# A change to a kernel

A Trainium2 kernel in raw Bass. Each change is traced through the code before it is run; then its result is given, and at the end why.

## The kernel

This version passes the check below. Parts that the changes do not touch are left out, as marked.

~~~python
from contextlib import ExitStack
import concourse.bass as bass
import numpy as np
from concourse import mybir
F32 = mybir.dt.float32
BF16 = mybir.dt.bfloat16
I32 = mybir.dt.int32
ALU = mybir.AluOpType
ACT = mybir.ActivationFunctionType
AX = mybir.AxisListType
P = 128
B, C, IMG = 8, 5, 128
PATCH = 8
GRID = IMG // PATCH
D = 256
NP_ = GRID * GRID
NTOK = NP_ + 1
ROWS = B * NTOK
HEADS, HD = 16, 16
E, F = 8, 1024
KC = D // P
NFEAT = C * PATCH * PATCH
FC = 64
FPART = [P, P, NFEAT - 2 * P]
BANK = 512
TILES = 2 * B
EPS = 1e-5
TEMP = 1.5
SLOTS = (2 * ROWS + E * (P - 1)) // P
# ... lines 30 to 37 stand in the diff
T_QM = T_KM + 32
T_HM = T_QM + 32
# ... lines 40 to 42 left out
def shape_tables():
# ... lines 44 to 48 left out
    cos = np.cos(ang)[lane % (HD // 2)].astype(np.float32)
    sign = np.where(lane < HD // 2, -1.0, 1.0).astype(np.float32)
    sin = (np.sin(ang)[lane % (HD // 2)] * sign[:, None]).astype(np.float32)
    eye = np.eye(P, dtype=np.float32)
# ... lines 53 to 71 stand in the diff
        tab[:, T_ROW + n] = -1.0 * (p % 32 == HD * (1 - n))
    tab[p, T_KM + 4 * ab + r] = 1
# ... lines 74 to 83 left out
    def __init__(self, eng, sem, apart=None):
        self.eng, self.sem, self.n, self.turn, self.apart = eng, sem, 0, 0, apart
    def done(self, ins, apart=None):
        ins.then_inc(self.sem, 1)
        self.n += 1
        wait(self.eng, self.sem, self.turn + self.n, apart or self.apart)
# ... lines 90 to 94 left out
def wait(eng, sem, value, apart=None):
# ... lines 96 to 99 left out
def vit_block(nc, x, cls_tok, tok_w, tok_gamma, w_qkv, w_out, b_out, f_gamma, f_beta, router_w, w1, w2,
# ... lines 101 to 103 left out
    def at(name, shape, dt, offset):
        return nc.alloc_sbuf_tensor_at(name, shape, dt, offset=offset)
    def size(shape, dt):
        n = 1
        for s in shape[1:]:
            n *= s
        return (n * (2 if dt == BF16 else 4) + 31) // 32 * 32
    class Region:
        def __init__(self, start):
            self.end = start
        def add(self, name, shape, dt=F32):
            t = at(name, shape, dt, self.end)
            self.end += size(shape, dt)
            return t
    with ctx:
        keep = Region(base[0])
        eye = keep.add("eye", [P, P])
        trib = keep.add("trib", [P, P], BF16)
        onesb = keep.add("onesb", [P, P], BF16)
        tab = keep.add("tab", [P, T_END])
# ... lines 124 to 128 left out
        lwt = keep.add("lwt", [P, SLOTS])
        gid = keep.add("gid", [P, SLOTS], I32)
        sid = keep.add("sid", [P, SLOTS], I32)
        eid = keep.add("eid", [1, SLOTS], I32)
        lgt = keep.add("lgt", [P, 17, E])
# ... lines 134 to 136 left out
        lo = Region(keep.end)
# ... lines 138 to 146 left out
        h = lo.add("h", [P, 4, 2, D])
        h1 = lo.add("h1", [P, 2, 2, D])
        xn = lo.add("xn", [P, 2, 2, D])
        xnt = lo.add("xnt", [P, KC, 2 * P])
# ... lines 151 to 157 stand in the diff
        rec = lo.add("rec", [P, NP_ // 32])
# ... lines 159 to 168 stand in the diff
        vblk = hi.add("vblk", [P, HEADS, 32])
        vcr = hi.add("vcr", [P, D])
        cqk = hi.add("cqk", [P, 4])
# ... lines 172 to 231 stand in the diff
        w1c = fx.add("w1c", [P, 2, KC, F])
        ht = fx.add("ht", [P, 2, F // P, P])
        yb = fx.add("yb", [P, 2, D])
        W_EXPERT = KC * F * 4
        w_start = nc.sbuf_usable_end // 64 * 64 - 2 * E * W_EXPERT
        wr = Region(w_start)
        w1_sb = wr.add("w1_sb", [P, E, KC, F])
        w2_sb = wr.add("w2_sb", [P, E, F // P, D])
# ... lines 240 to 245 stand in the diff
        m_ps = [ctx.enter_context(nc.psum_tensor(f"m_ps{n}", [P, BANK], F32)) for n in range(2)]
        bank = [s_ps[:, 0:BANK], s_ps[:, BANK:], st_ps[:, 0:BANK], st_ps[:, BANK:],
                o_ps[0][:, :], o_ps[1][:, :], m_ps[0][:, :], m_ps[1][:, :]]
        xn_rows = nc.dram_tensor("xn_rows", [ROWS, D], F32).ap()
        def sem(name):
            return ctx.enter_context(nc.semaphore(name))
        pool_passed = sem("pool_passed")
        x_in = [sem(f"x_in{n}") for n in range(3)]
# ... lines 254 to 260 stand in the diff
        wt_centred = sem("wt_centred")
        x_turned0, xt_dve, xt_act = sem("x_turned0"), sem("xt_dve"), sem("xt_act")
        setup_ready, setup_act, setup_dve = sem("setup_ready"), sem("setup_act"), sem("setup_dve")
        cls_stats, zc_turned, cls_norm, zc_ready, ztc_ready = sem("cls_stats"), sem("zc_turned"), sem("cls_norm"), sem("zc_ready"), sem("ztc_ready")
        cls_proj, cls_set = sem("cls_proj"), sem("cls_set")
        m_full = [sem("m_full0"), sem("m_full1")]
        m_free = [sem("m_free0"), sem("m_free1")]
        u_stats, g_ready, g_stats, tok_norm, z_ready, h_ready = (
            sem("u_stats"), sem("g_ready"), sem("g_stats"), sem("tok_norm"), sem("z_ready"), sem("h_ready"))
        qr_ready, kr_ready, qm_ready, km_ready = sem("qr_ready"), sem("kr_ready"), sem("qm_ready"), sem("km_ready")
        scq_in = [sem("scq_in0"), sem("scq_in1")]
        s_full, s_max, d_ready, pck_ready = sem("s_full"), sem("s_max"), sem("d_ready"), sem("pck_ready")
        mrow_in = [sem("mrow_in0"), sem("mrow_in1")]
        st_full, exp_done, pv_done, o_turned, oc_ready = (
            sem("st_full"), sem("exp_done"), sem("pv_done"), sem("o_turned"), sem("oc_ready"))
        h1_stats, post_norm, u2_ready, base_ready, xn_ready = (
            sem("h1_stats"), sem("post_norm"), sem("u2_ready"), sem("base_ready"), sem("xn_ready"))
        xn_out, base_out = [sem("xn_out0"), sem("xn_out1")], [sem("base_out0"), sem("base_out1")]
        tail_out = sem("tail_out")
# ... lines 280 to 288 stand in the diff
            sem("g2_ready"), sem("y_ready"), sem("y_added"))
# ... lines 290 to 299 stand in the diff
            i, s = divmod(k, 8)
            uses = []
# ... lines 302 to 333 left out
        def taken(eng, *use):
            _, _, free, n = m_of(*use)
            eng.wait_ge(free, n + 1)
# ... lines 337 to 363 left out
        def _(sp):
# ... lines 365 to 395 left out
            def store_xn(i):
                sp.wait_ge(xn_ready, i + 1)
                dst = xn_rows[i * NP_:(i + 1) * NP_, :].rearrange("(t p) d -> p t d", t=2)
                sp.dma_start(dst, xn[:, i % 2, :, :]).then_inc(xn_out[i % 2], 16)
            for k in range(LAST):
# ... lines 401 to 403 left out
                if s == 0 and has(i):
# ... lines 405 to 410 stand in the diff
                if i == B and s == 7:
# ... lines 412 to 418 stand in the diff
            sp.dma_start(out[ROWS:ROWS + P, :], h1[:, (B - 1) % 2, 0, :]).then_inc(tail_out, 16)
            sp.wait_ge(cxn_ready, 1)
            sp.dma_start(xn_rows[B * NP_:ROWS, :], xnc[:, :]).then_inc(tail_out, 16)
            sp.wait_ge(tail_out, 16 * 3)
            for n in range(2):
                sp.wait_ge(base_out[n], 16 * B // 2)
            sp.wait_ge(y_added, 16 * SLOTS)
        @block.gpsimd
        def _(pool):
# ... lines 428 to 508 left out
            for k in range(LAST):
# ... lines 510 to 527 left out
                if i == B and s == 7:
# ... lines 529 to 541 stand in the diff
                pool.wait_ge(xn_out[n], 16 * B // 2)
# ... lines 543 to 570 left out
        def _(act):
# ... lines 572 to 622 left out
            def mask_k(j):
                act.wait_ge(kr_ready, j + 1)
                for ab in range(2):
                    act.activation(km[:, j % 2, ab, :, :], kr[:, j % 2, :, :], ACT.Identity,
                                   bias=tab[:, T_ROW + ab:T_ROW + ab + 1],
                                   scale=tab[:, T_MASK + ab:T_MASK + ab + 1]).then_inc(km_ready, 1)
            def exp_scores(n):
                act.wait_ge(st_full, n + 1)
                act.activation(pt[:, n % 4, :, :, :].rearrange("p r t q -> p (r t q)"), st_ps[:, :], ACT.Exp,
                               scale=1.0 / HD ** 0.5).then_inc(exp_done, 1)
            def exp_cls(i, c):
# ... lines 634 to 639 stand in the diff
                for t in range(2):
                    act.activation(xn[:, i % 2, t, :], h1[:, i % 2, t, :], ACT.Identity, bias=rp[:, i % 2, 3, t:t + 1],
                                   scale=rp[:, i % 2, 2, t:t + 1]).then_inc(u2_ready, 1)
            def make_base(i):
                for t in range(2):
                    act.activation(h1[:, i % 2, t, :], h1[:, i % 2, t, :], ACT.Identity, bias=rp[:, i % 2, 5, t:t + 1],
                                   scale=rp[:, i % 2, 4, t:t + 1]).then_inc(base_ready, 1)
# ... lines 647 to 663 left out
            for k in range(LAST):
# ... lines 665 to 669 left out
                if s == 7 and has(i + 1):
# ... lines 671 to 676 stand in the diff
                    make_base(i - 3)
# ... lines 678 to 706 left out
                if i == B and s == 6:
                    act.wait_ge(c_post, 1)
                    act.activation(xnc[:, :], h1c[:, :], ACT.Identity, bias=rp[0:B, 2, 3, 0:1],
                                   scale=rp[0:B, 2, 2, 0:1]).then_inc(cu2_ready, 1)
                    act.activation(h1c[:, :], h1c[:, :], ACT.Identity, bias=rp[0:B, 2, 5, 0:1],
                                   scale=rp[0:B, 2, 4, 0:1]).then_inc(cbase_ready, 1)
                if i == B + 1 and s == 1:
# ... lines 714 to 721 stand in the diff
                act.activation(xgt[:, par, :, :], bank[4][:, 0:D].rearrange("p (k q) -> p k q", k=KC),
                               ACT.Copy).then_inc(xgt_ready, 1)
            def silu(t, par):
                wait(act, g2_ready, t - 1)
                for half in range(2):
                    wait(act, g1_ready, 2 * t + half + 1)
                    act.activation(ht[:, par, half * 4:half * 4 + 4, :],
                                   bank[2 * par + half].rearrange("p (c q) -> p c q", c=4), ACT.Silu).then_inc(silu_done, 1)
# ... lines 730 to 736 left out
        def _(dve):
# ... lines 738 to 851 left out
            def set_cls():
# ... lines 853 to 855 left out
                for c in range(KC):
                    dve.tensor_scalar(kcb[:, c, :], tab[:, T_KM:T_KM + 32], cqk[:, 2 + c:3 + c], None, ALU.mult)
                    step.done(dve.tensor_scalar(qcb[:, c, :], tab[:, T_QM:T_QM + 32], cqk[:, c:c + 1], None, ALU.mult))
                    dve.tensor_copy(q128[:, c, :, 8 * c:8 * c + 8],
                                    qcb[:, c, 0:8].unsqueeze(1).to_broadcast([P, B, 8])).then_inc(cls_set, 1)
                hm = tab[0:CR, T_HM:T_HM + HEADS].unsqueeze(2).to_broadcast([CR, HEADS, HD])
                dve.tensor_tensor(out=vblk[0:CR, :, 0:HD], in0=bank[5][0:CR, 0:D].rearrange("p (h i) -> p h i", i=HD),
                                  in1=hm, op=ALU.mult).then_inc(cls_set, 1)
                dve.tensor_copy(vblk[0:CR, :, HD:32], hm).then_inc(cls_set, 1)
                dve.tensor_copy(vcr[0:1, :], bank[5][0:1, 0:D]).then_inc(cls_set, 1)
# ... lines 866 to 871 stand in the diff
            set_cls()
            stats_u(1)
            stats_g(1)
            rotate(0, "q", 0, qr, qr_ready)
# ... lines 876 to 878 left out
            for k in range(LAST):
# ... lines 880 to 910 left out
                if s == 6:
                    if has(i - 2):
                        stats_h1(i - 2)
                    if has(i - 3):
# ... lines 915 to 920 stand in the diff
                    dve.wait_ge(cls_set, CLS_SETS)
                    step.done(dve.tensor_reduce(out=scol[:, 0:1], in_=scq[:, :], op=ALU.max, axis=AX.X))
# ... lines 923 to 934 left out
                if i == B and s == 4:
# ... lines 936 to 939 left out
                    taken(dve, "c_op")
                    moments(3, [h1c[:, :]], mv[:, 3, 1], ch_stats)
                if i == B + 1 and s == 3:
# ... lines 943 to 1037 stand in the diff
                for k in range(KC):
                    dve.tensor_copy(w1c[:, par, k, :], w1_sb[:, e, k, :]).then_inc(w1_ready, 1)
            def scale_y(t, par):
# ... lines 1041 to 1055 stand in the diff
        @block.tensor
        def _(pe):
            def mm(out_, lhs, rhs, start, stop):
                return pe.matmul(out_, lhs, rhs, start=start, stop=stop)
# ... lines 1060 to 1184 left out
            def out_project(i):
                m, full = use_bank("op", i)
                pe.wait_ge(oc_ready, 2 * i + 2)
                for t in range(2):
# ... lines 1189 to 1194 stand in the diff
                for t in range(2):
                    for kk in range(KC):
                        c0 = kk * NP_ + t * P
                        last = pe.transpose(m[:, c0:c0 + P], xn[:, i % 2, t, kk * P:(kk + 1) * P], eye[:, :])
# ... lines 1199 to 1242 left out
            for k in range(LAST):
# ... lines 1244 to 1252 left out
                        project(i + 1, "q")
                if s == 1 and has(i + 2):
# ... lines 1255 to 1260 stand in the diff
                    if has(i):
                        turn_max(i, 0)
# ... lines 1263 to 1314 left out
                if i == B + 1 and s == 2:
                    m, full = use_bank("c_lg")
                    taken(pe, "c_xnt")
# ... lines 1318 to 1335 stand in the diff
                for k in range(KC):
                    last = pe.transpose(bank[4][:, k * P:(k + 1) * P], xg[:, par, k * P:(k + 1) * P], eye[:, :])
                last.then_inc(x_turned, 1)
            def gemm1(t, par):
                wait(pe, xgt_ready, t + 1)
                wait(pe, w1_ready, KC * (t + 1))
                for half in range(2):
                    wait(pe, silu_done, 2 * t - 3 + half)
# ... lines 1344 to 1349 left out
            def gemm2(t, par, e):
                wait(pe, y_ready, t - 1)
                for c in range(F // P):
                    if c % 4 == 0:
                        wait(pe, silu_done, 2 * t + c // 4 + 1)
                    last = mm(bank[5 + par][:, 0:D], ht[:, par, c, :], w2_sb[:, e, c, :], c == 0, c == F // P - 1)
# ... lines 1356 to 1364 stand in the diff
            def tile(t, par, more):
                e_before = expert(t - 1)
                gemm1(t, par)
                if more:
                    turn_g(t + 1, 1 - par)
                gemm2(t - 1, 1 - par, e_before)
# ... lines 1371 to 1388 left out
~~~

## The check

Each version is built for the chip and then run in the instruction-level simulator with its race detector on. The run must end, and the outputs must be finite and agree with the reference within bounds. A version can fail by a data race, a semaphore race, a deadlock, NaN or inf, wrong values, a read of memory that it has not written, or a refusal by the build. The simulator fills memory that was never written with NaN and refuses most reads of bytes that still belong to an earlier tile. The race detector takes semaphore waits and drains, with what follows from them, as order. Queue order serves between TensorE's matmuls and transposes, except in the row-tile case below; on another engine it does not order a compute instruction's write after an earlier compute instruction's read, whatever the distance. It also counts as data races, when nothing orders them, two engines on one PSUM bank and 32-partition quadrant, reads included; two matmuls from different row tiles of one tiling mode into one bank and quadrant; and two Pool instructions in which different Q7 cores both read or both write the same 16 partitions, the cores being counted from each operand's start partition. A wait on an engine's compute instruction covers its earlier compute instructions. Most reads of SBUF or PSUM bytes last written under another tensor's name are refused, padding included.

## Change 1, to the kernel above

~~~diff
--- before.py
+++ after.py
@@ -30,8 +30,9 @@
 CLS = B
 CR = 64
 LAG = 7
-T_DUMMY, T_IDHI, T_IDLO, T_VALID, T_INV, T_DESC, T_J128, T_I128, T_I40, T_RESET = (
-    0, 1, 18, 35, 52, 69, 77, 94, 222, 262)
+GROUPS = ((0, 14), (14, 17))
+T_DUMMY, T_P, T_FIRST, T_VALID, T_INV, T_DESC, T_J128, T_I128, T_I40, T_RESET = (
+    0, 1, 2, 36, 53, 54, 62, 79, 207, 247)
 T_MASK = T_RESET + E * 17
 T_ROW = T_MASK + 2
 T_KM = T_ROW + 2
@@ -53,19 +54,18 @@
     tri = np.triu(np.ones((P, P), np.float32), 1)
     tab = np.zeros((P, T_END), np.float32)
     tab[:, T_DUMMY] = ROWS + p - 1
-    tab[:, T_IDHI:T_IDHI + TILES] = np.arange(TILES) // 2
-    tab[:, T_IDLO:T_IDLO + TILES] = p[:, None] + np.arange(TILES) % 2 * P
-    tab[:, T_IDHI + TILES] = B
-    tab[:, T_IDLO + TILES] = p
+    tab[:, T_P] = p
+    tab[:, T_FIRST:T_FIRST + 34] = np.tile(np.arange(1, 18) * P, 2)
     valid = np.ones((P, 17), np.float32)
     valid[B:, 16] = 0
     tab[:, T_VALID:T_VALID + 17] = valid
-    tab[:, T_INV:T_INV + 17] = (1 - valid) * 8192
+    tab[B:, T_INV] = 8192
     tab[:, T_DESC:T_DESC + E] = E - np.arange(E)
     tab[:, T_J128:T_J128 + 17] = np.arange(17) * P
     tab[:, T_I128:T_I128 + P] = np.arange(P)
     tab[:, T_I40:T_I40 + SLOTS] = np.arange(SLOTS)
-    tab[:, T_RESET:T_RESET + E * 17] = np.tile(np.arange(17) != 0, E)
+    for t0, t1 in GROUPS:
+        tab[:, T_RESET + E * t0:T_RESET + E * t1] = np.tile(np.arange(t1 - t0) != 0, E)
     r, ab = p // 32, p // HD % 2
     for n in range(2):
         tab[:, T_MASK + n] = ab == n
@@ -151,7 +151,6 @@
         h1c = lo.add("h1c", [B, D])
         xnc = lo.add("xnc", [B, D])
         xntc = lo.add("xntc", [P, KC, B])
-        oc_at = lo.end
         oc = lo.add("oc", [P, 2, KC, NP_])
         oq = lo.add("oq", [P, 2, NP_])
         ot = lo.add("ot", [P, NP_])
@@ -159,10 +158,20 @@
         xin = at("xin", [P, C, PATCH, GRID, PATCH], F32, x_at)
         assert x_at + size([P, NFEAT * GRID], F32) <= lo.end
         hi = Region(lo.end)
+        turned = hi.add("turned", [P, 2, KC, NP_])
+        zt = hi.add("zt", [P, KC, NP_])
+        z = hi.add("z", [P, 2, D])
+        g = hi.add("g", [P, 2, 2, D])
+        qr = hi.add("qr", [P, 2, KC, NP_])
+        kr = hi.add("kr", [P, 2, KC, NP_])
+        xs = at("xs", [P, GRID, NFEAT], F32, lo.end)
+        assert lo.end + size([P, NFEAT * GRID], F32) <= hi.end
+        wqkv_t = hi.add("wqkv_t", [P, KC, 3 * D])
+        cos = hi.add("cos", [P, NP_])
+        sin = hi.add("sin", [P, NP_])
+        gam_t = hi.add("gam_t", [P, D])
         pt = hi.add("pt", [P, 4, 2, 2, NP_])
         km = hi.add("km", [P, 2, 2, KC, NP_])
-        xs = at("xs", [P, GRID, NFEAT], F32, lo.end)
-        assert lo.end + size([P, NFEAT * GRID], F32) <= hi.end
         scls = hi.add("scls", [P, 2, NP_])
         mrow = hi.add("mrow", [CR, 2, NP_])
         pck = hi.add("pck", [P, 2, 2, NP_])
@@ -172,60 +181,54 @@
         kcb = hi.add("kcb", [P, KC, 32])
         qcb = hi.add("qcb", [P, KC, 32])
         q128 = hi.add("q128", [P, KC, B, HEADS])
-        zc = hi.add("zc", [CR, D])
-        ztc = hi.add("ztc", [P, KC, CR])
         mx = hi.add("mx", [P, 2, 2, 64])
-        wqkv_t = hi.add("wqkv_t", [P, KC, 3 * D])
-        cos = hi.add("cos", [P, NP_])
-        sin = hi.add("sin", [P, NP_])
-        gam_t = hi.add("gam_t", [P, D])
-        wt = hi.add("wt", [P, 3, D])
-        wmean = hi.add("wmean", [P, 3])
-        usb = hi.add("usb", [P, 2, D])
-        g = hi.add("g", [P, 2, 2, D])
-        z = hi.add("z", [P, 2, D])
-        zt = hi.add("zt", [P, KC, NP_])
-        turned = hi.add("turned", [P, 2, KC, NP_])
-        qr = hi.add("qr", [P, 2, KC, NP_])
-        kr = hi.add("kr", [P, 2, KC, NP_])
         qm = hi.add("qm", [P, 3, 2, KC, NP_])
         vv = hi.add("vv", [P, B, 2, HEADS, 32])
-        xt = hi.add("xt", [P, 3, B, NP_])
-        wq_raw = hi.add("wq_raw", [P, 6, D])
-        wo_in = hi.add("wo_in", [P, KC, D])
-        r_raw = hi.add("r_raw", [E, D])
-        tri_f = hi.add("tri_f", [P, P])
         scq = hi.add("scq", [P, NTOK])
         pcq = hi.add("pcq", [P, NTOK])
         ptc = hi.add("ptc", [P, 2, B, 32])
         ptk = hi.add("ptk", [P, B, 32])
         om = hi.add("om", [P, 2, D])
         scol = hi.add("scol", [P, 4])
-        ro = Region(oc_at)
-        sel = [ro.add(f"sel{k}", [P, 17, E]) for k in range(2)]
+        spent = hi.end
+        zc = hi.add("zc", [CR, D])
+        ztc = hi.add("ztc", [P, KC, CR])
+        wmean = hi.add("wmean", [P, 3])
+        wt = hi.add("wt", [P, 3, D])
+        usb = hi.add("usb", [P, 2, D])
+        xt = hi.add("xt", [P, 3, B, NP_])
+        wq_raw = hi.add("wq_raw", [P, 6, D])
+        wo_in = hi.add("wo_in", [P, KC, D])
+        r_raw = hi.add("r_raw", [E, D])
+        tri_f = hi.add("tri_f", [P, P])
+        ro = Region(lo.end)
+        sel = ro.add("sel", [P, 2, 17, E])
         prob = ro.add("prob", [P, 17, E])
-        tmp8 = ro.add("tmp8", [P, 17, E])
-        col = [ro.add(f"col{k}", [P, 17]) for k in range(3)]
+        tmp8 = ro.add("tmp8", [P, 2, 17, E])
+        col = [ro.add(f"col{k}", [P, 17]) for k in range(2)]
         topw = ro.add("topw", [P, 2, 17])
         mask = ro.add("mask", [P, 17, E], BF16)
-        tot = ro.add("tot", [P, E, 17])
-        cum = ro.add("cum", [P, E, 17])
+        tot = [ro.add(f"tot{n}", [P, E, t1 - t0]) for n, (t0, t1) in enumerate(GROUPS)]
+        cum = [ro.add(f"cum{n}", [P, E, t1 - t0]) for n, (t0, t1) in enumerate(GROUPS)]
         posn = ro.add("posn", [P, 17, E])
-        ntl = ro.add("ntl", [P, 3, E])
+        ntl = ro.add("ntl", [P, 4, E])
         big17 = ro.add("big17", [P, E, 17])
-        pos2 = ro.add("pos2", [P, 2, 17])
-        posi = ro.add("posi", [P, 2, 17], I32)
+        rank = ro.add("rank", [P, 2, 17])
+        rnki = ro.add("rnki", [P, 2, 17], I32)
         poa = ro.add("poa", [P, 2, 17], I32)
         pop = ro.add("pop", [P, 2, 17], I32)
-        poaf = ro.add("poaf", [P, 34])
-        popf = ro.add("popf", [P, 34])
+        poaf = ro.add("poaf", [P, 2, 17])
+        popf = ro.add("popf", [P, 2, 17])
+        slot = ro.add("slot", [P, 2, 17])
         wres = ro.add("wres", [P, 34])
         wpart = ro.add("wpart", [P, 3, 34], BF16)
-        vals = ro.add("vals", [P, 34, 6, SLOTS], BF16)
-        lst = ro.add("lst", [P, 7, SLOTS])
+        ohp = ro.add("ohp", [P, 34, P], BF16)
+        ones = ro.add("ones", [P, 34, SLOTS], BF16)
+        vals = ro.add("vals", [P, 34, 5, SLOTS], BF16)
+        lst = ro.add("lst", [P, 5, SLOTS])
+        idx = ro.add("idx", [P, 2, SLOTS], I32)
         ecmp = ro.add("ecmp", [1, SLOTS, E])
         esum = ro.add("esum", [1, SLOTS])
-        ohp = ro.add("ohp", [P, 34, P], BF16)
         fx = Region(keep.end)
         xg = fx.add("xg", [P, 2, D])
         xgt = fx.add("xgt", [P, 2, KC, P])
@@ -240,6 +243,8 @@
         assert wr.end <= nc.sbuf_usable_end and max(fx.end, ro.end, lo.end) <= w_start, (fx.end, ro.end, lo.end, w_start)
         assert hi.end <= nc.sbuf_usable_end, hi.end
         EARLY = range(E - (wr.end - hi.end) // W_EXPERT, E)
+        MID = range(E - (wr.end - spent) // W_EXPERT, EARLY.start)
+        assert len(MID) == 5
         s_ps = ctx.enter_context(nc.psum_tensor("s_ps", [P, 2 * BANK], F32))
         st_ps = ctx.enter_context(nc.psum_tensor("st_ps", [P, 2 * BANK], F32))
         o_ps = [ctx.enter_context(nc.psum_tensor(f"o_ps{n}", [P, BANK], F32)) for n in range(2)]
@@ -254,7 +259,7 @@
         eye_sem, wt_in, cls_in, gam_in, wq_in, tab_sem, late_in = (
             sem("eye_sem"), sem("wt_in"), sem("cls_in"), sem("gam_in"), sem("wq_in"), sem("tab_sem"), sem("late_in"))
         w_early_in = sem("w_early_in")
-        w_late_in = sem("w_late_in")
+        w_mid_in, w_late_in = sem("w_mid_in"), sem("w_late_in")
         pool_step, dve_step, act_step = sem("pool_step"), sem("dve_step"), sem("act_step")
         cleared, pool_cleared = sem("cleared"), sem("pool_cleared")
         xs_ready = [sem(f"xs_ready{c}") for c in range(C)]
@@ -280,9 +285,9 @@
         c_prob, c_exp = sem("c_prob"), sem("c_exp")
         ch_stats, c_post, cu2_ready, cbase_ready, cxn_ready = (
             sem("ch_stats"), sem("c_post"), sem("cu2_ready"), sem("cbase_ready"), sem("cxn_ready"))
-        ro_d, ex_ready, mask_ready, rank_ready, oh_ready, wp_ready, wv_ready, list_ready, route_done = (
-            sem("ro_d"), sem("ex_ready"), sem("mask_ready"), sem("rank_ready"), sem("oh_ready"),
-            sem("wp_ready"), sem("wv_ready"), sem("list_ready"), sem("route_done"))
+        ro_d, ex_ready, mask_ready, rank_ready, oh_ready, iv_ready, wv_ready, list_ready, wlist_ready, eid_ready, route_done = (
+            sem("ro_d"), sem("ex_ready"), sem("mask_ready"), sem("rank_ready"), sem("oh_ready"), sem("iv_ready"),
+            sem("wv_ready"), sem("list_ready"), sem("wlist_ready"), sem("eid_ready"), sem("route_done"))
         xg_in = [sem("xg_in0"), sem("xg_in1")]
         x_turned, xgt_ready, w1_ready, g1_ready, silu_done, g2_ready, y_ready, y_added = (
             sem("x_turned"), sem("xgt_ready"), sem("w1_ready"), sem("g1_ready"), sem("silu_done"),
@@ -290,10 +295,10 @@
         gid_ready = sem("gid_ready")
         CLEARS = 11
         CLS_SETS = 6
-        OH_CUTS = ((0, 9), (9, 17), (17, 26), (26, 34))
         TAB_DMAS = 3
         LATE_DMAS = 6
         LAST = 8 * (B + 2) + 7
+        AT_TOP, AT_RANK, AT_COUNT = 8 * (B + 1) + 6, 8 * (B + 1) + 7, 8 * (B + 1) + 7
         def has(j):
             return 0 <= j < B
         def m_uses(k):
@@ -405,6 +410,12 @@
                     store_scq(i)
                 if s == 4 and has(i):
                     store_max(i, 0)
+                if s % 4 == 0 and 0 <= (k - 8 * (B - 2) - 4) // 4 < len(MID):
+                    e = MID[(k - 8 * (B - 2) - 4) // 4]
+                    sp.wait_ge(setup_dve, 3)
+                    sp.wait_ge(u_stats, B)
+                    sp.wait_ge(g_ready, B)
+                    sp.dma_start(w2_sb[:, e, :, :], w2_v[:, e, :, :]).then_inc(w_mid_in, 16)
                 if s == 2 and has(i - 3):
                     store_base(i - 3)
                     store_xn(i - 3)
@@ -412,7 +423,7 @@
                     sp.wait_ge(pv_done, 4 * B)
                     for e in range(E):
                         sp.dma_start(w1_sb[:, e, :, :], w1_v[:, e, :, :]).then_inc(w_late_in, 16)
-                    for e in range(EARLY.start):
+                    for e in range(MID.start):
                         sp.dma_start(w2_sb[:, e, :, :], w2_v[:, e, :, :]).then_inc(w_late_in, 16)
             sp.wait_ge(cbase_ready, 1)
             sp.dma_start(out[0:ROWS, :].rearrange("(b n) d -> b n d", n=NTOK)[:, 0, :], h1c[:, :]).then_inc(tail_out, 16)
@@ -529,13 +540,6 @@
                     pool.wait_ge(cu2_ready, 1)
                     step.done(pool.tensor_tensor(out=xnc[:, :], in0=xnc[:, :], in1=gam_f[0:B, :], op=ALU.mult))
                     pool.tensor_tensor(out=xnc[:, :], in0=xnc[:, :], in1=bet_f[0:B, :], op=ALU.add).then_inc(cxn_ready, 1)
-            for k in range(2):
-                half = slice(17 * k, 17 * k + 17)
-                pool.wait_ge(wp_ready, k + 1)
-                for n in range(3):
-                    pool.tensor_tensor(out=vals[:, half, 3 + n, :], in0=vals[:, half, 2, :],
-                                       in1=wpart[:, n, half].unsqueeze(2).to_broadcast([P, 17, SLOTS]),
-                                       op=ALU.mult).then_inc(wv_ready, 1)
             pool.wait_ge(gid_ready, 1)
             pool.wait_ge(tail_out, 16 * 3)
             for n in range(2):
@@ -634,6 +638,10 @@
                 act.wait_ge(d_ready, 2 * i + c + 1)
                 rows = pck[32 * c:32 * c + 8, i % 2, c, :]
                 act.activation(rows, rows, ACT.Exp, scale=1.0 / HD ** 0.5).then_inc(pck_ready, 1)
+            def exp_router(n):
+                t0, t1 = GROUPS[n]
+                act.wait_ge(ro_d, n + 1)
+                act.activation(prob[:, t0:t1, :], tmp8[:, 0, t0:t1, :], ACT.Exp, scale=1.0 / TEMP).then_inc(ex_ready, 1)
             def make_u2(i):
                 act.wait_ge(post_norm, i + 1)
                 wait(act, xn_out[i % 2], 16 * (i // 2))
@@ -671,6 +679,8 @@
                     copy_v(i + 1)
                 if 0 <= k - LAG < 8 * B:
                     exp_scores(k - LAG)
+                if k == 8 * (B + 1) + 7:
+                    exp_router(0)
                 if s == 0 and has(i - 3):
                     make_u2(i - 3)
                 if s == 1 and has(i - 3):
@@ -714,8 +724,7 @@
                     m, full, free, n = m_of("c_xnt")
                     act.wait_ge(full, n + 1)
                     act.activation(xntc[:, :, :], m[:, 0:KC * B].rearrange("p (k b) -> p k b", k=KC), ACT.Copy).then_inc(free, 1)
-            act.wait_ge(ro_d, 1)
-            act.activation(prob[:, :, :], tmp8[:, :, :], ACT.Exp, scale=1.0 / TEMP).then_inc(ex_ready, 1)
+            exp_router(1)
             act.activation(unused[:, :], tab[:, 0:1], ACT.Silu)
             def copy_xgt(t, par):
                 wait(act, x_turned, t + 1)
@@ -866,6 +875,65 @@
             def set_self():
                 dve.wait_ge(cls_proj, 3)
                 dve.tensor_copy(scq[:, NP_:NTOK], bank[0][:, 0:1]).then_inc(cls_set, 1)
+            desc = tab[:, T_DESC:T_DESC + E].unsqueeze(1).to_broadcast([P, 17, E])
+            def top_two(n):
+                t0, t1 = GROUPS[n]
+                nt = t1 - t0
+                def wide(ap):
+                    return ap[:, t0:t1].unsqueeze(2).to_broadcast([P, nt, E])
+                pr, tm, d = prob[:, t0:t1, :], tmp8[:, 0, t0:t1, :], desc[:, t0:t1, :]
+                step.done(dve.tensor_reduce(out=col[0][:, t0:t1], in_=lgt[:, t0:t1, :], op=ALU.max, axis=AX.X))
+                dve.tensor_tensor(out=tm, in0=lgt[:, t0:t1, :], in1=wide(col[0]), op=ALU.subtract).then_inc(ro_d, 1)
+                dve.wait_ge(ex_ready, n + 1)
+                step.done(dve.tensor_reduce(out=col[0][:, t0:t1], in_=pr, op=ALU.add, axis=AX.X))
+                step.done(dve.reciprocal(col[1][:, t0:t1], col[0][:, t0:t1]))
+                step.done(dve.tensor_tensor(out=pr, in0=pr, in1=wide(col[1]), op=ALU.mult))
+                for k in range(2):
+                    step.done(dve.tensor_reduce(out=topw[:, k, t0:t1], in_=pr, op=ALU.max, axis=AX.X))
+                    step.done(dve.tensor_tensor(out=tm, in0=pr, in1=wide(topw[:, k, :]), op=ALU.is_equal))
+                    step.done(dve.tensor_tensor(out=tm, in0=tm, in1=d, op=ALU.mult))
+                    step.done(dve.tensor_reduce(out=col[0][:, t0:t1], in_=tm, op=ALU.max, axis=AX.X))
+                    step.done(dve.tensor_tensor(out=sel[:, k, t0:t1, :], in0=d, in1=wide(col[0]), op=ALU.is_equal))
+                    if k == 0:
+                        step.done(dve.scalar_tensor_tensor(out=pr, in0=sel[:, 0, t0:t1, :], scalar=-4.0, in1=pr,
+                                                           op0=ALU.mult, op1=ALU.add))
+                step.done(dve.tensor_tensor(out=tm, in0=sel[:, 0, t0:t1, :], in1=sel[:, 1, t0:t1, :], op=ALU.add))
+                dve.tensor_tensor(out=mask[:, t0:t1, :], in0=tm, in1=wide(tab[:, T_VALID:T_VALID + 17]),
+                                  op=ALU.mult).then_inc(mask_ready, 1)
+            def count(n):
+                t0, t1 = GROUPS[n]
+                dve.wait_ge(rank_ready, 2 * n + 2)
+                flat = lambda ap: ap[:, :, :].rearrange("p e t -> p (e t)")
+                step.done(dve.tensor_copy(tot[n][:, :, :], bank[1][:, E * t0:E * t1].rearrange("p (t e) -> p e t", e=E)))
+                step.done(dve.tensor_tensor_scan(flat(cum[n]), tab[:, T_RESET + E * t0:T_RESET + E * t1], flat(tot[n]), 0.0,
+                                                 ALU.mult, ALU.add))
+            def ranks(n):
+                t0, t1 = GROUPS[n]
+                nt = t1 - t0
+                rk = rank[:, :, t0:t1]
+                step.done(dve.tensor_tensor(out=tot[n][:, :, :], in0=cum[n][:, :, :], in1=tot[n][:, :, :], op=ALU.subtract))
+                if n == 1:
+                    step.done(dve.tensor_tensor(out=tot[1][:, :, :], in0=tot[1][:, :, :],
+                                                in1=cum[0][:, :, t0 - 1:t0].to_broadcast([P, E, nt]), op=ALU.add))
+                step.done(dve.tensor_tensor(out=posn[:, t0:t1, :], in0=bank[0][:, E * t0:E * t1].rearrange("p (t e) -> p t e", e=E),
+                                            in1=tot[n][:, :, :].rearrange("p e t -> p t e"), op=ALU.add))
+                step.done(dve.tensor_tensor(out=tmp8[:, :, t0:t1, :], in0=sel[:, :, t0:t1, :],
+                                            in1=posn[:, t0:t1, :].unsqueeze(1).to_broadcast([P, 2, nt, E]), op=ALU.mult))
+                step.done(dve.tensor_reduce(out=rk, in_=tmp8[:, :, t0:t1, :], op=ALU.add, axis=AX.X))
+                if n == 1:
+                    step.done(dve.tensor_scalar(rank[:, :, 16], rank[:, :, 16], tab[:, T_INV:T_INV + 1], None, ALU.add))
+                step.done(dve.tensor_copy(rnki[:, :, t0:t1], rk))
+                step.done(dve.tensor_scalar(poa[:, :, t0:t1], rnki[:, :, t0:t1], 7, None, ALU.logical_shift_right))
+                step.done(dve.tensor_scalar(pop[:, :, t0:t1], rnki[:, :, t0:t1], P - 1, None, ALU.bitwise_and))
+                step.done(dve.tensor_copy(poaf[:, :, t0:t1], poa[:, :, t0:t1]))
+                step.done(dve.tensor_copy(popf[:, :, t0:t1], pop[:, :, t0:t1]))
+            def rows_of(n):
+                t0, t1 = GROUPS[n]
+                for k in range(2):
+                    dve.tensor_tensor(out=ohp[:, 17 * k + t0:17 * k + t1, :],
+                                      in0=popf[:, k, t0:t1].unsqueeze(2).to_broadcast([P, t1 - t0, P]),
+                                      in1=tab[:, T_I128:T_I128 + P].unsqueeze(1).to_broadcast([P, t1 - t0, P]),
+                                      op=ALU.is_equal).then_inc(oh_ready, 1)
             stats_u(0)
             stats_g(0)
             dve.wait_ge(tab_sem, 16 * TAB_DMAS)
@@ -915,6 +983,14 @@
                         copy_lgt(i - 3)
                 if s == 7 and has(i - 1):
                     normal(i - 1, 2)
+                if k == AT_TOP:
+                    for b in range(GROUPS[0][1] // 2):
+                        taken(dve, "lg", b)
+                    top_two(0)
+                if k == AT_COUNT:
+                    count(0)
+                    ranks(0)
+                    rows_of(0)
                 if i == B - 1 and s == 2:
                     for n in range(2):
                         dve.wait_ge(scq_in[n], 32 * B // 2)
@@ -943,95 +1019,55 @@
                     m, full, free, n = m_of("c_lg")
                     dve.wait_ge(full, n + 1)
                     dve.tensor_copy(lgt[0:B, TILES, :], m[0:B, 0:E]).then_inc(free, 1)
-            def b17(ap):
-                return ap.unsqueeze(2).to_broadcast([P, 17, E])
-            desc = tab[:, T_DESC:T_DESC + E].unsqueeze(1).to_broadcast([P, 17, E])
             taken(dve, "c_lg")
-            taken(dve, "lg", B - 2)
-            taken(dve, "lg", B - 1)
-            step.done(dve.tensor_reduce(out=col[0][:, :], in_=lgt[:, :, :], op=ALU.max, axis=AX.X))
-            dve.tensor_tensor(out=tmp8[:, :, :], in0=lgt[:, :, :], in1=b17(col[0][:, :]), op=ALU.subtract).then_inc(ro_d, 1)
-            dve.wait_ge(ex_ready, 1)
-            step.done(dve.tensor_reduce(out=col[0][:, :], in_=prob[:, :, :], op=ALU.add, axis=AX.X))
-            step.done(dve.reciprocal(col[1][:, :], col[0][:, :]))
-            step.done(dve.tensor_tensor(out=prob[:, :, :], in0=prob[:, :, :], in1=b17(col[1][:, :]), op=ALU.mult))
-            for k in range(2):
-                step.done(dve.tensor_reduce(out=topw[:, k, :], in_=prob[:, :, :], op=ALU.max, axis=AX.X))
-                step.done(dve.tensor_tensor(out=tmp8[:, :, :], in0=prob[:, :, :], in1=b17(topw[:, k, :]), op=ALU.is_equal))
-                step.done(dve.tensor_tensor(out=tmp8[:, :, :], in0=tmp8[:, :, :], in1=desc, op=ALU.mult))
-                step.done(dve.tensor_reduce(out=col[0][:, :], in_=tmp8[:, :, :], op=ALU.max, axis=AX.X))
-                step.done(dve.tensor_tensor(out=sel[k][:, :, :], in0=desc, in1=b17(col[0][:, :]), op=ALU.is_equal))
+            for b in range(GROUPS[0][1] // 2, B):
+                taken(dve, "lg", b)
+            top_two(1)
+            count(1)
+            ends = [cum[n][:, :, t1 - t0 - 1] for n, (t0, t1) in enumerate(GROUPS)]
+            step.done(dve.tensor_tensor(out=ntl[:, 3, :], in0=ends[0], in1=ends[1], op=ALU.add))
+            step.done(dve.tensor_tensor(out=big17[:, :, :], in0=ntl[:, 3, :].unsqueeze(2).to_broadcast([P, E, 17]),
+                                        in1=tab[:, T_J128:T_J128 + 17].unsqueeze(1).to_broadcast([P, E, 17]), op=ALU.is_gt))
+            step.done(dve.tensor_reduce(out=ntl[:, 0, :], in_=big17[:, :, :], op=ALU.add, axis=AX.X))
+            step.done(dve.tensor_tensor_scan(ntl[:, 1, :], tab[:, T_VALID:T_VALID + E], ntl[:, 0, :], 0.0, ALU.mult, ALU.add))
+            step.done(dve.tensor_tensor(out=ntl[:, 2, :], in0=ntl[:, 1, :], in1=ntl[:, 0, :], op=ALU.subtract))
+            ranks(1)
+            step.done(dve.tensor_tensor(out=tmp8[:, :, :, :], in0=sel[:, :, :, :],
+                                        in1=ntl[:, 2:3, :].unsqueeze(1).to_broadcast([P, 2, 17, E]), op=ALU.mult))
+            step.done(dve.tensor_reduce(out=slot[:, :, :], in_=tmp8[:, :, :, :], op=ALU.add, axis=AX.X))
+            step.done(dve.tensor_tensor(out=slot[:, :, :], in0=slot[:, :, :], in1=poaf[:, :, :], op=ALU.add))
+            def b17n(ap, n):
+                return ap.unsqueeze(2).to_broadcast([P, 17, n])
+            halves = [slice(17 * k, 17 * k + 17) for k in range(2)]
+            for k, half in enumerate(halves):
+                step.done(dve.tensor_tensor(out=ones[:, half, :], in0=b17n(slot[:, k, :], SLOTS),
+                                            in1=tab[:, T_I40:T_I40 + SLOTS].unsqueeze(1).to_broadcast([P, 17, SLOTS]),
+                                            op=ALU.is_equal))
+                dve.tensor_tensor(out=vals[:, half, 0, :], in0=ones[:, half, :],
+                                  in1=b17n(tab[:, T_FIRST + 17 * k:T_FIRST + 17 * k + 17], SLOTS), op=ALU.mult)
+                dve.tensor_scalar(vals[:, half, 1, :], ones[:, half, :], tab[:, T_P:T_P + 1], None, ALU.mult).then_inc(iv_ready, 1)
                 if k == 0:
-                    step.done(dve.scalar_tensor_tensor(out=prob[:, :, :], in0=sel[0][:, :, :], scalar=-4.0,
-                                                       in1=prob[:, :, :], op0=ALU.mult, op1=ALU.add))
-            step.done(dve.tensor_tensor(out=tmp8[:, :, :], in0=sel[0][:, :, :], in1=sel[1][:, :, :], op=ALU.add))
-            dve.tensor_tensor(out=mask[:, :, :], in0=tmp8[:, :, :], in1=b17(tab[:, T_VALID:T_VALID + 17]),
-                              op=ALU.mult).then_inc(mask_ready, 1)
+                    rows_of(1)
+            step.done(dve.tensor_tensor(out=ecmp[:, :, :], in0=ntl[0:1, 1:2, :].to_broadcast([1, SLOTS, E]),
+                                        in1=tab[0:1, T_I40:T_I40 + SLOTS].unsqueeze(2).to_broadcast([1, SLOTS, E]), op=ALU.is_le))
+            step.done(dve.tensor_reduce(out=esum[:, :], in_=ecmp[:, :, :], op=ALU.add, axis=AX.X))
+            dve.tensor_scalar(eid[:, :], esum[:, :], float(E - 1), None, ALU.min).then_inc(eid_ready, 1)
+            row, token, hi, part, free_ = (lst[:, n, :] for n in range(5))
+            dve.wait_ge(list_ready, 1)
+            step.done(dve.tensor_copy(lst[:, 0:2, :], bank[2][:, 0:2 * SLOTS].rearrange("p (v s) -> p v s", v=2)))
+            step.done(dve.tensor_tensor(out=row, in0=row, in1=token, op=ALU.add))
+            step.done(dve.tensor_scalar(token, row, -float(P), 0.0, ALU.add, ALU.max))
+            dve.tensor_copy(gid[:, :], token).then_inc(gid_ready, 1)
             tw = topw[:, :, :].rearrange("p k t -> p (k t)")
             step.done(dve.tensor_copy(wpart[:, 0, :], tw))
             step.done(dve.tensor_tensor(out=wres[:, :], in0=tw, in1=wpart[:, 0, :], op=ALU.subtract))
             step.done(dve.tensor_copy(wpart[:, 1, :], wres[:, :]))
             step.done(dve.tensor_tensor(out=wpart[:, 2, :], in0=wres[:, :], in1=wpart[:, 1, :], op=ALU.subtract))
-            dve.wait_ge(rank_ready, 2)
-            step.done(dve.tensor_copy(tot[:, :, :], bank[1][:, 0:17 * E].rearrange("p (t e) -> p e t", e=E)))
-            step.done(dve.tensor_tensor_scan(cum[:, :, :].rearrange("p e t -> p (e t)"), tab[:, T_RESET:T_RESET + E * 17],
-                                             tot[:, :, :].rearrange("p e t -> p (e t)"), 0.0, ALU.mult, ALU.add))
-            step.done(dve.tensor_tensor(out=tot[:, :, :], in0=cum[:, :, :], in1=tot[:, :, :], op=ALU.subtract))
-            step.done(dve.tensor_tensor(out=big17[:, :, :], in0=cum[:, :, 16:17].to_broadcast([P, E, 17]),
-                                        in1=tab[:, T_J128:T_J128 + 17].unsqueeze(1).to_broadcast([P, E, 17]), op=ALU.is_gt))
-            step.done(dve.tensor_reduce(out=ntl[:, 0, :], in_=big17[:, :, :], op=ALU.add, axis=AX.X))
-            step.done(dve.tensor_tensor_scan(ntl[:, 1, :], tab[:, T_VALID:T_VALID + E], ntl[:, 0, :], 0.0, ALU.mult, ALU.add))
-            step.done(dve.tensor_tensor(out=ntl[:, 2, :], in0=ntl[:, 1, :], in1=ntl[:, 0, :], op=ALU.subtract))
-            step.done(dve.tensor_scalar(ntl[:, 2, :], ntl[:, 2, :], float(P), None, ALU.mult))
-            step.done(dve.tensor_tensor(out=posn[:, :, :], in0=bank[0][:, 0:17 * E].rearrange("p (t e) -> p t e", e=E),
-                                        in1=tot[:, :, :].rearrange("p e t -> p t e"), op=ALU.add))
-            step.done(dve.tensor_tensor(out=posn[:, :, :], in0=posn[:, :, :],
-                                        in1=ntl[:, 2:3, :].to_broadcast([P, 17, E]), op=ALU.add))
-            for k in range(2):
-                step.done(dve.tensor_tensor(out=tmp8[:, :, :], in0=posn[:, :, :], in1=sel[k][:, :, :], op=ALU.mult))
-                step.done(dve.tensor_reduce(out=col[2][:, :], in_=tmp8[:, :, :], op=ALU.add, axis=AX.X))
-                step.done(dve.tensor_tensor(out=pos2[:, k, :], in0=col[2][:, :], in1=tab[:, T_INV:T_INV + 17], op=ALU.add))
-            step.done(dve.tensor_copy(posi[:, :, :], pos2[:, :, :]))
-            step.done(dve.tensor_scalar(poa[:, :, :], posi[:, :, :], 7, None, ALU.logical_shift_right))
-            step.done(dve.tensor_scalar(pop[:, :, :], posi[:, :, :], P - 1, None, ALU.bitwise_and))
-            step.done(dve.tensor_copy(poaf[:, :], poa[:, :, :].rearrange("p k t -> p (k t)")))
-            step.done(dve.tensor_copy(popf[:, :], pop[:, :, :].rearrange("p k t -> p (k t)")))
-            def b17n(ap, n):
-                return ap.unsqueeze(2).to_broadcast([P, 17, n])
-            halves = [slice(17 * k, 17 * k + 17) for k in range(2)]
             for half in halves:
-                dve.tensor_tensor(out=vals[:, half, 2, :], in0=b17n(poaf[:, half], SLOTS),
-                                  in1=tab[:, T_I40:T_I40 + SLOTS].unsqueeze(1).to_broadcast([P, 17, SLOTS]),
-                                  op=ALU.is_equal).then_inc(wp_ready, 1)
-            for k, half in enumerate(halves):
-                dve.wait_ge(wp_ready, k + 1)
-                for n, src in ((0, tab[:, T_IDHI:T_IDHI + 17]), (1, tab[:, T_IDLO:T_IDLO + 17])):
-                    dve.tensor_tensor(out=vals[:, half, n, :], in0=vals[:, half, 2, :], in1=b17n(src, SLOTS), op=ALU.mult)
-                for c0, c1 in OH_CUTS[2 * k:2 * k + 2]:
-                    dve.tensor_tensor(out=ohp[:, c0:c1, :], in0=popf[:, c0:c1].unsqueeze(2).to_broadcast([P, c1 - c0, P]),
-                                      in1=tab[:, T_I128:T_I128 + P].unsqueeze(1).to_broadcast([P, c1 - c0, P]),
-                                      op=ALU.is_equal).then_inc(oh_ready, 1)
-            step.done(dve.tensor_tensor(out=ecmp[:, :, :], in0=ntl[0:1, 1:2, :].to_broadcast([1, SLOTS, E]),
-                                        in1=tab[0:1, T_I40:T_I40 + SLOTS].unsqueeze(2).to_broadcast([1, SLOTS, E]), op=ALU.is_le))
-            step.done(dve.tensor_reduce(out=esum[:, :], in_=ecmp[:, :, :], op=ALU.add, axis=AX.X))
-            step.done(dve.tensor_scalar(eid[:, :], esum[:, :], float(E - 1), None, ALU.min))
-            dve.wait_ge(list_ready, 1)
-            step.done(dve.tensor_copy(lst[:, 0:6, :], bank[2][:, 0:6 * SLOTS].rearrange("p (v s) -> p v s", v=6)))
-            hi, lo, used, row = lst[:, 0, :], lst[:, 1, :], lst[:, 2, :], lst[:, 6, :]
-            step.done(dve.scalar_tensor_tensor(out=row, in0=hi, scalar=float(GRID * GRID), in1=lo,
-                                               op0=ALU.mult, op1=ALU.add))
-            dve.tensor_copy(gid[:, :], row).then_inc(gid_ready, 1)
-            step.done(dve.tensor_tensor(out=lwt[:, :], in0=lst[:, 3, :], in1=lst[:, 4, :], op=ALU.add))
-            step.done(dve.tensor_tensor(out=lwt[:, :], in0=lwt[:, :], in1=lst[:, 5, :], op=ALU.add))
-            step.done(dve.scalar_tensor_tensor(out=row, in0=row, scalar=1.0, in1=hi, op0=ALU.add, op1=ALU.add))
-            step.done(dve.tensor_scalar(lst[:, 4, :], lo, float(GRID * GRID), -float(ROWS + 1), ALU.mult, ALU.add))
-            step.done(dve.scalar_tensor_tensor(out=lst[:, 5, :], in0=hi, scalar=float(B), in1=lst[:, 4, :],
-                                               op0=ALU.is_ge, op1=ALU.mult))
-            step.done(dve.tensor_tensor(out=row, in0=row, in1=lst[:, 5, :], op=ALU.add))
-            step.done(dve.tensor_scalar(used, used, -1.0, 1.0, ALU.mult, ALU.add))
-            step.done(dve.scalar_tensor_tensor(out=row, in0=used, scalar=tab[:, T_DUMMY:T_DUMMY + 1],
-                                               in1=row, op0=ALU.mult, op1=ALU.add))
-            dve.tensor_copy(sid[:, :], row).then_inc(route_done, 1)
+                for n in range(3):
+                    last = dve.tensor_tensor(out=vals[:, half, 2 + n, :], in0=ones[:, half, :], in1=b17n(wpart[:, n, half], SLOTS),
+                                             op=ALU.mult)
+                last.then_inc(wv_ready, 1)
             def copy_w1(t, par):
                 wait(dve, g1_ready, 2 * t - 2)
                 e = dve.value_load(eid[0:1, bass.ds(t, 1)], min_val=0, max_val=E - 1)
@@ -1041,15 +1077,33 @@
                 wait(dve, g2_ready, t + 1)
                 wait(dve, y_added, 16 * (t - 1))
                 dve.tensor_scalar(yb[:, par, :], bank[5 + par][:, 0:D], lwt[:, bass.ds(t, 1)], None, ALU.mult).then_inc(y_ready, 1)
-            dve.wait_ge(route_done, 1)
+            dve.wait_ge(eid_ready, 1)
             dve.wait_ge(tail_out, 16 * 3)
             for n in range(2):
                 dve.wait_ge(xn_out[n], 16 * B // 2)
                 dve.wait_ge(base_out[n], 16 * B // 2)
             dve.wait_ge(w_early_in, 16 * len(EARLY))
-            dve.wait_ge(w_late_in, 16 * (2 * E - len(EARLY)))
+            dve.wait_ge(w_mid_in, 16 * len(MID))
+            dve.wait_ge(w_late_in, 16 * (E + MID.start))
             copy_w1(0, 0)
             copy_w1(1, 1)
+            step.done(dve.tensor_copy(idx[:, 0, :], token))
+            step.done(dve.tensor_scalar(idx[:, 1, :], idx[:, 0, :], 8, None, ALU.logical_shift_right))
+            step.done(dve.tensor_copy(hi, idx[:, 1, :]))
+            step.done(dve.tensor_scalar(free_, row, 0.0, None, ALU.is_equal))
+            step.done(dve.scalar_tensor_tensor(out=row, in0=token, scalar=1.0, in1=hi, op0=ALU.add, op1=ALU.add))
+            step.done(dve.tensor_scalar(part, token, -float(B * NP_), float(NP_), ALU.add, ALU.mult))
+            step.done(dve.tensor_scalar(part, part, -float(ROWS + 1), None, ALU.add))
+            step.done(dve.scalar_tensor_tensor(out=part, in0=hi, scalar=float(B), in1=part, op0=ALU.is_ge, op1=ALU.mult))
+            step.done(dve.tensor_tensor(out=row, in0=row, in1=part, op=ALU.add))
+            step.done(dve.scalar_tensor_tensor(out=row, in0=free_, scalar=tab[:, T_DUMMY:T_DUMMY + 1], in1=row,
+                                               op0=ALU.mult, op1=ALU.add))
+            dve.tensor_copy(sid[:, :], row).then_inc(route_done, 1)
+            dve.wait_ge(wlist_ready, 1)
+            wl = bank[7][:, 0:3 * SLOTS].rearrange("p (v s) -> p v s", v=3)
+            step.done(dve.tensor_copy(lst[:, 2:5, :], wl))
+            step.done(dve.tensor_tensor(out=lwt[:, :], in0=lst[:, 2, :], in1=lst[:, 3, :], op=ALU.add))
+            step.done(dve.tensor_tensor(out=lwt[:, :], in0=lwt[:, :], in1=lst[:, 4, :], op=ALU.add))
             tile_pairs(dve, 0, SLOTS - 2, lambda t, par: (copy_w1(t + 2, par), scale_y(t, par)))
             scale_y(SLOTS - 2, 0)
             scale_y(SLOTS - 1, 1)
@@ -1189,6 +1243,12 @@
                     for c in range(KC):
                         last = mm(m[:, t * D:(t + 1) * D], oc[:, i % 2, c, t * P:(t + 1) * P], wo_t[:, c, :], c == 0, c == KC - 1)
                 last.then_inc(full, 1)
+            def rank_group(n):
+                t0, t1 = GROUPS[n]
+                pe.wait_ge(mask_ready, n + 1)
+                flat = mask[:, t0:t1, :].rearrange("p t e -> p (t e)")
+                mm(bank[0][:, E * t0:E * t1], trib[:, :], flat, True, True).then_inc(rank_ready, 1)
+                mm(bank[1][:, E * t0:E * t1], onesb[:, :], flat, True, True).then_inc(rank_ready, 1)
             def turn_xn(i):
                 m, full = use_bank("xnt", i)
                 pe.wait_ge(xn_ready, i + 1)
@@ -1255,6 +1315,8 @@
                     project_u(i + 2)
                 if s == 2 and has(i + 1):
                     project(i + 1, "k")
+                if k == AT_RANK:
+                    rank_group(0)
                 if s == 3 and has(i - 3):
                     turn_xn(i - 3)
                 if s == 4:
@@ -1318,18 +1380,25 @@
                     for kk in range(KC):
                         last = mm(m[0:B, 0:E], xntc[:, kk, :], r_t[:, kk, :], kk == 0, kk == KC - 1)
                     last.then_inc(full, 1)
-            pe.wait_ge(mask_ready, 1)
-            flat = mask[:, :, :].rearrange("p t e -> p (t e)")
-            mm(bank[0][:, 0:17 * E], trib[:, :], flat, True, True).then_inc(rank_ready, 1)
-            mm(bank[1][:, 0:17 * E], onesb[:, :], flat, True, True).then_inc(rank_ready, 1)
+            rank_group(1)
+            oh_order = [17 * k + t for n in range(2) for k in range(2) for t in range(*GROUPS[n])]
+            oh_start = {17 * k + GROUPS[n][0]: 2 * n + k + 1 for n in range(2) for k in range(2)}
+            iv_order = sorted(range(34), key=lambda c: (c // 17, oh_order.index(c)))
+            got = set()
+            for c in iv_order:
+                if c in oh_start:
+                    pe.wait_ge(oh_ready, oh_start[c])
+                if c // 17 not in got:
+                    got.add(c // 17)
+                    pe.wait_ge(iv_ready, c // 17 + 1)
+                last = mm(bank[2][:, 0:2 * SLOTS], ohp[:, c, :], vals[:, c, 0:2, :].rearrange("p v s -> p (v s)"),
+                          c == iv_order[0], c == iv_order[-1])
+            last.then_inc(list_ready, 1)
             for c in range(34):
-                for n, (c0, _) in enumerate(OH_CUTS):
-                    if c == c0:
-                        pe.wait_ge(oh_ready, n + 1)
                 if c % 17 == 0:
-                    pe.wait_ge(wv_ready, 3 * (c // 17 + 1))
-                last = mm(bank[2][:, 0:6 * SLOTS], ohp[:, c, :], vals[:, c, :, :].rearrange("p v s -> p (v s)"), c == 0, c == 33)
-            last.then_inc(list_ready, 1)
+                    pe.wait_ge(wv_ready, c // 17 + 1)
+                last = mm(bank[7][:, 0:3 * SLOTS], ohp[:, c, :], vals[:, c, 2:5, :].rearrange("p v s -> p (v s)"), c == 0, c == 33)
+            last.then_inc(wlist_ready, 1)
             def turn_g(t, par):
                 wait(pe, xg_in[par], 8 * (t - par) + 16)
                 wait(pe, xgt_ready, t)
@@ -1356,9 +1425,10 @@
                 last.then_inc(g2_ready, 1)
             def expert(t):
                 return pe.value_load(eid[0:1, bass.ds(t, 1)], min_val=0, max_val=E - 1)
-            pe.wait_ge(route_done, 1)
+            pe.wait_ge(eid_ready, 1)
             pe.wait_ge(w_early_in, 16 * len(EARLY))
-            pe.wait_ge(w_late_in, 16 * (2 * E - len(EARLY)))
+            pe.wait_ge(w_mid_in, 16 * len(MID))
+            pe.wait_ge(w_late_in, 16 * (E + MID.start))
             turn_g(0, 0)
             gemm1(0, 0)
             turn_g(1, 1)
~~~

### Trace

1. The hunks in order.
- Table columns are repacked: `T_P`, `T_FIRST`, a one-column `T_INV`, and `T_RESET` split by `GROUPS`.
- `oc_at` goes. `hi` is reordered, `xs` now aliases `turned..kr`, and setup buffers move behind `spent`.
- The routing region `ro` moves to `lo.end`, with new `slot`, `ones`, `idx`, and `tot`/`cum` in two parts.
- `MID` and `w_mid_in` are added, with w2 loads from k=52.
- Semaphores `iv_ready`, `wlist_ready`, `eid_ready` are new and `wp_ready` goes. The Pool weight products are removed.
- ACT gets `exp_router` at k=79 and after the loop.
- DVE gets `top_two`, `count`, `ranks`, `rows_of` at k=78/79 and after the loop. The lists are split and the `sid`/`lwt` work moves later.
- PE gets `rank_group`, then a token list in bank 2 and a weight list in bank 7.

2. Table. ROWS=2056, and SLOTS=(4112+1016)//128=40. The columns are P 1, FIRST 2..35, VALID 36..52, INV 53, DESC 54..61, J128 62..78, I128 79..206, I40 207..246, RESET 247. Nothing overlaps. RESET holds 8·14=112 columns and then 8·3=24, which matches `E * t0:E * t1`.

3. Do the new formulas give the old values? FIRST is 128(t+1), at most 2176=17·128, which is exact in BF16, as is p≤127. The list gives row=128(t+1)+p, and `token` is 128t+p, the old `gid`. For an image token sid=token+1+(token>>8). For class c the token is 2048+c: 2048+c+9+256c−2057=257c, which is right. A free entry has row 0, token 0, then 1+ROWS+p−1=ROWS+p, the old dummy row. `free_` is computed before `row` is overwritten. These values agree.

4. Ranks. `ranks(1)` adds `cum[0][:, :, 13:14]`, the inclusive count of tiles 0..13. The total is `ends[0]+ends[1]`. The slot is the expert's first tile plus rank>>7. Invalid rows (p≥8, tile 16) gain 8192, so their slot is at least 64 and matches none of 40. `ntl` uses columns VALID..VALID+7, all ones. Operands have at most three free dimensions, and broadcasts start from size-1 dimensions.

5. Schedule of group 0. At k=78, i=9, s=6, DVE does `copy_lgt(6)` and then waits for `lg` 0..6, so all 14 tiles are in. `top_two(0)` raises ro_d to 1, ACT answers at k=79 with ex_ready 1, and mask_ready becomes 1. PE at k=79 raises rank_ready to 2, and DVE `count(0)` waits for 2. Is there a cycle? DVE stops at the end of k=78 on ACT's k=79 item; the printed ACT items before it concern earlier batches and need DVE items that precede `top_two`. PE needs only the mask. No cycle shows. Group 1 wants 2, 2 and 4.

6. Banks. `rank_group(1)` restarts banks 0 and 1 at columns 112..135. A start clears written bits over the bank and leaves data, as the Trainium skill's PSUM page says, so group 0's values survive. It waits for mask_ready 2, issued after `ranks(0)` completed, so DVE and PE do not meet there. Bank 2 is read after list_ready, and `gemm1(1)` reaches it only after `w1_ready` and the gather, both later than that read. Bank 7 is written after `mask_ready` 2, when DVE has consumed `c_lg` and every `lg`. FFN uses banks 0..6, so the late read of bank 7 is alone.

7. PE waits. oh_ready runs 1, 2 from `rows_of(0)` and 3, 4 from `rows_of(1)`. The order is c=0 (oh 1, iv 1), 14 (oh 3), 17 (oh 2, iv 2), 31 (oh 4), ending at 33. DVE issues iv 1, then `rows_of(1)`, then iv 2, before waiting for list_ready. wv_ready takes 1 then 2, and wlist_ready follows. DVE waits for wlist_ready after `copy_w1(1, 1)`, which asks only for g1_ready 0. This does not block.

8. ro over hi. Small items up to `wpart` take 7168 bytes, `ohp` ends at 15872, `ones` 18592, `vals` 32192, `esum` 34752. In hi, `turned..kr` end at 20480, `gam_t` at 29696, `pt` at 46080. So ro covers projection buffers and the start of `pt`. DVE first writes after consuming PE's lg(6), which follows batch 7's attention in PE order, and after the chain through ACT and Pool. These old readers are done by the printed order; hidden helpers are not judged.

9. fx against late ro reads. `w1c` ends at keep.end+20480 and fx at +30720. The printed lo items sum to 27744 bytes, so `ohp` starts at least 27744+7168=34912 past keep.end. PE may still read `ohp`/`vals` while DVE writes `w1c`; the bytes are disjoint. Any touch of `yb` on `sel` comes after its last use.

10. xs is 20480 bytes, exactly `turned..kr`. A u projection needs every feature for all columns, hence all xs transposes first, and `g`, `z`, `turned`, `qr`, `kr` derive from it. The clears are left out.

11. Space. hi up to `spent` is 120448 and in all 161440. The tail of 40992 bytes is 5·8192+32, so `len(MID)==5` except for a 32-byte window of remainders. If EARLY has at least one member, lo.end+161440+8192 ≤ end, so ro.end ≤ end−134880, below w_start=end−131072 (with rounding under 64). The base is hidden, so the rest cannot be formed.

12. MID loads: k=52, 56, 60, 64, 68, i.e. five. They write over buffers among `zc..tri_f`. u_stats B covers DVE's earlier `set_cls`, which is behind cls_proj, and PE's xt/wt reads behind u(7). g_ready B should cover Pool's `usb` reads; the increments per batch are left out, so this is the riskiest spot. u(7) is projected at k=41, so there is no deadlock.

13. Late w1 at k=71 now also covers `scls`, `mrow`, `pck`, `vblk`. Their readers feed scq_in, d_ready and pv, and `pv_done` 4B is waited for. That closes it.

14. Removed waits. DVE and PE use `eid_ready`, which follows `eid`. `sid` ends in `.then_inc(route_done, 1)`, for which Pool waits, and `lwt` ends in `step.done`. Both consumers wait for 16·5 plus 16·(E+MID.start), which equals the DMAs issued.

15. Weighing: no printed line gives a certain fault. The riskiest new access is the MID DMA over `usb`/`xt`, closed by `sp.wait_ge(g_ready, B)` with `u_stats`, provided one increment per batch. The forecast is a pass, with a data race as the leading alternative.

Verdict before the run: it passes the check (chance of passing: 76 in 100).

### Result

The version passed the check.

## Why change 1 passed

A near version failed with a data race:

~~~text
PsumBankConflict: PSUM bank conflict (core 0): PE WRITE(st_ps) and the earlier DVE READ(st_ps) both use PSUM bank 3, partitions 0-31, and nothing orders them: the earlier instruction is DVE instruction #518 and engine PE is only synchronized with DVE instructions through #506.
Prior Instruction I-2617 : DVE TensorCopy wait:S[wlist_ready]>=1 out=[dt.float32@lst_153_set+80:[[200, 128], [1, 120]]] in=[dt.float32@st_ps_set+512:[[1024, 128], [1, 120]]]  update:S[dve_step]++1
[cut]
~~~

From that version to this one:

~~~diff
--- before.py
+++ after.py
@@ -1101,5 +1101,5 @@
             dve.tensor_copy(sid[:, :], row).then_inc(route_done, 1)
             dve.wait_ge(wlist_ready, 1)
-            wl = bank[3][:, 0:3 * SLOTS].rearrange("p (v s) -> p v s", v=3)
+            wl = bank[7][:, 0:3 * SLOTS].rearrange("p (v s) -> p v s", v=3)
             step.done(dve.tensor_copy(lst[:, 2:5, :], wl))
             step.done(dve.tensor_tensor(out=lwt[:, :], in0=lst[:, 2, :], in1=lst[:, 3, :], op=ALU.add))
@@ -1398,5 +1398,5 @@
                 if c % 17 == 0:
                     pe.wait_ge(wv_ready, c // 17 + 1)
-                last = mm(bank[3][:, 0:3 * SLOTS], ohp[:, c, :], vals[:, c, 2:5, :].rearrange("p v s -> p (v s)"), c == 0, c == 33)
+                last = mm(bank[7][:, 0:3 * SLOTS], ohp[:, c, :], vals[:, c, 2:5, :].rearrange("p v s -> p (v s)"), c == 0, c == 33)
             last.then_inc(wlist_ready, 1)
             def turn_g(t, par):
~~~

The place most open to breakage is the late read of the weight list. DVE issues `copy_w1(0, 0)` and `copy_w1(1, 1)` first, then the eleven instructions that end in `sid`, and only then copies the list out of PSUM. PE's `gemm1(1, ...)` waits for `w1_ready` at `KC * (t + 1)` = 4, which the last copy of `copy_w1(1, 1)` meets. That wait covers nothing DVE issues later.

The expert phase uses `bank[2 * par + half]` for the first product, `bank[4]` for transposes and `bank[5 + par]` for the second. With par 1 and half 1 the first product lands in bank 3, the second half of `st_ps`. In the near version the list was there, and the message fits exactly: the `TensorCopy` behind `wlist_ready` is DVE #518, PE is synchronized through #506, and twelve instructions after #506 is #518. The PE writer is not named and the matmul lines are left out; it is likely the first product of tile 1, half 1.

Here `bank[7][:, 0:3 * SLOTS]` holds the list. No printed expert-phase access uses bank 7, and its last router use is consumed before `mask_ready` 2. The deciding rule, from the check and the message, is that two engines on one bank and quadrant must be ordered. The Trainium skill's PSUM page gives the same hazard for the chip.

The trace in hindsight. The forecast was right. Step 6 decided it: "FFN uses banks 0..6, so the late read of bank 7 is alone". It also separated bank 2, read before the `w1_ready` increments, from bank 7, read after them. The closing step ranked the `MID` loads as the riskiest access, while the near run shows the late list read was at least as exposed. Step 12 rested on left-out increments of `g_ready`, steps 8 and 10 on unprinted helpers and clears, and steps 9, 11 and 13 on unprinted sizes or the hidden base. The pass settles for the checker that these accesses are ordered, that `len(MID)` is 5, and that the space fits.

To carry over. When a result's PSUM read is moved behind work that already releases another engine, check that its bank is not one the released engine reads or writes with nothing to order that access after the read, since a wait on an earlier instruction does not cover the later read.
